# A change to a kernel

A Trainium2 kernel in raw Bass. Each change is traced through the code before it is run; then its result is given, and at the end why.

## The inputs

The reference program's inputs, by name, type and shape:

~~~text
x: float32 [1250, 512]
src: int32 [41250]
dst: int32 [41250]
edge_attr_4: float32 [41250, 4]
edge_attr_8: float32 [41250, 8]
L0_gnn_W_up0: float32 [128, 128]
L0_gnn_W_up1: float32 [128, 128]
L0_gnn_W_mlp1: float32 [8, 64]
L0_gnn_W_mlp2: float32 [64, 64]
L0_gnn_W_mlp3: float32 [64, 64]
L0_gnn_W_mlp4: float32 [64, 512]
L0_gnn_W_out0: float32 [256, 128]
L0_gnn_W_out1: float32 [256, 128]
L0_mix_Wq: float32 [512, 512]
L0_mix_bq: float32 [512]
L0_mix_Wk: float32 [512, 512]
L0_mix_bk: float32 [512]
L0_mix_Wv: float32 [512, 512]
L0_mix_bv: float32 [512]
L0_mix_Wl: float32 [512, 512]
L0_mix_bl: float32 [512]
L0_ffn_ln_g: float32 [512]
L0_ffn_ln_b: float32 [512]
L0_ffn_w_r: float32 [8, 512]
L0_ffn_b_r: float32 [8]
L0_ffn_W1: float32 [8, 512, 2048]
L0_ffn_b1: float32 [8, 2048]
L0_ffn_W2: float32 [8, 2048, 512]
L0_ffn_b2: float32 [8, 512]
L1_gnn_W1: float32 [512, 1024]
L1_gnn_b1: float32 [1024]
L1_gnn_W2: float32 [1024, 512]
L1_gnn_b2: float32 [512]
L1_mix_w_qkv: float32 [512, 1536]
L1_mix_w_out: float32 [512, 512]
L1_mix_b_out: float32 [512]
L1_mix_ln_scale: float32 [512]
L1_ffn_router_w: float32 [11, 512]
L1_ffn_W1: float32 [6, 512, 341]
L1_ffn_b1: float32 [6, 341]
L1_ffn_W2: float32 [6, 341, 512]
L1_ffn_b2: float32 [6, 512]
~~~

## The kernel

This version passes the check below. Parts that the changes do not touch are left out, as marked.

~~~python
import math
from contextlib import ExitStack
import concourse.bass as bass
from concourse import mybir
P = 128
F32 = mybir.dt.float32
BF16 = mybir.dt.bfloat16
F16 = mybir.dt.float16
F32R = mybir.dt.float32r
I32 = mybir.dt.int32
ALU = mybir.AluOpType
ACT = mybir.ActivationFunctionType
AX_X = mybir.AxisListType.X
RMAX = bass.bass_isa.ReduceOp.max
# ... lines 15 to 31 left out
def graph_block_kernel(nc, A, out):
# ... lines 33 to 35 left out
    NP = NT * P
# ... lines 37 to 39 left out
    R = A["edge_attr_8"].shape[1]
# ... lines 41 to 52 left out
    GRAIN, BLOCK, GROUP = 32, 28, 16
    NB = -(-N // BLOCK)
    assert NB % 2 == 1 and (NB - 1) * BLOCK + GRAIN <= NP
# ... lines 56 to 61 left out
    STEPS = BLOCK + 1
# ... lines 63 to 69 left out
    with ctx:
# ... lines 71 to 81 left out
        msg_dram = dram("msg_dram", (NB * BLOCK, QUANTITIES * MUL))
# ... lines 83 to 118 left out
        big_a = sb("big_a", [P, NT * NP])
# ... lines 120 to 212 left out
        node_steps = table_space.take(NT * STEPS).rearrange("p (a n) -> p a n", a=NT)
# ... lines 214 to 232 left out
        hot_step = [edge_space2.take(NT * STEPS).bitcast(BF16).rearrange("p (j a n) -> p j a n", j=2, a=NT) for q in range(HALVES)]
        block_steps = [edge_space2.take(NT * STEPS).rearrange("p (a n) -> p a n", a=NT) for k in range(2)]
        msg_stage = [edge_space2.take(3 * MUL) for k in range(2)]
        adj_stage = [edge_space2.take(NT * STEPS).rearrange("p (a n) -> p a n", a=NT) for k in range(2)]
# ... lines 237 to 243 left out
        halves = [slice(0, HID), slice(HID, 2 * HID)]
# ... lines 245 to 249 left out
        adj_psum = [psum[:, 2 + k, 0:NT * STEPS] for k in range(2)]
# ... lines 251 to 330 left out
        adj_flushed = sem("adj_flushed")
        adj_turned = sem("adj_turned")
        out_stored = sem("out_stored")
        EX = A["L0_ffn_w_r"].shape[0]
# ... lines 335 to 337 left out
        TILES = (TOP * N + EX * P) // P
# ... lines 339 to 392 left out
        adj_T = grid(big_a, 0, NT, NP)
# ... lines 394 to 429 left out
        XN_PIECES = [slice(t * P, min(t + 2, NT) * P) for t in range(0, NT, 2)]
# ... lines 431 to 539 left out
        for n in ("routers", "router_bias", "biases", "expert_b2", "adj_T",
# ... lines 541 to 612 left out
        def block_units(eng, b):
            return eng.value_load(span[0:1, 1, bass.ds(b, 1)], min_val=1, max_val=EDGE_UNITS)
        def expert_bounds(eng, i):
            return [eng.value_load(first_tile_int[0:1, bass.ds(2 * i + k, 1)], min_val=min(k, 1), max_val=TILES - (k < 2))
                    for k in range(3)]
        def step_counter(eng, name):
            step = eng.alloc_register(name)
            eng.reg_mov(step, 0)
            return step
        def next_step(eng, step):
            eng.reg_add(step, step, 1)
            return eng.snap(step, min_val=1, max_val=NB * EDGE_UNITS)
        tile_cols = [slice(t * P, t * P + P) for t in range(NT)]
        comp = [slice(0, MUL)] + [slice(MUL + m, D, 3) for m in range(3)]
# ... lines 627 to 645 left out
        def _(sp):
# ... lines 647 to 714 left out
            last_use = [sp.alloc_register(f"sp_last_use{k}") for k in range(2)]
            def record_load(k, s, x0):
                seen = sp.snap(last_use[k], min_val=0, max_val=NB * EDGE_UNITS)
# ... lines 718 to 722 left out
                sp.dma_start(unit_record[k].rearrange("p (c k) -> p c k", c=2),
                             record_rows[bass.ds(x0, 2 * P), :].rearrange("(c p) k -> p c k", p=P)).then_inc(record_loaded, 16)
                sp.reg_mov(last_use[k], s)
# ... lines 726 to 735 left out
            at = sp.alloc_register("sp_at")
            for k in range(2):
                sp.reg_mov(last_use[k], 0)
            def block_loads(b, k):
                first = sp.value_load(span[0:1, 0, bass.ds(b, 1)], min_val=0, max_val=XPAD - 2 * P)
                sp.reg_mov(at, first)
                with sp.Fori(0, block_units(sp, b)) as u:
                    s = next_step(sp, step)
                    x0 = sp.snap(at, min_val=0, max_val=XPAD - 2 * P)
                    record_load(k, s, x0)
                    for c in range(2):
                        hidden_load(c, s, bass.ds(x0 + c * P, P))
# ... lines 748 to 752 left out
            hidden_load(0, next_step(sp, step), slice(0, P))
            sp.wait_ge(padding_ready, 4)
            for t in range(NT):
                if t == MSG_FIRST:
                    sp.wait_ge(msg_flushed, NB + 2)
                last_block = min((t * P + P - 1) // BLOCK, NB - 1)
# ... lines 759 to 762 left out
            sp.wait_ge(adj_turned, NB + 4)
            sp.dma_start(adj_dram, adj_T).then_inc(adj_stored, 16)
# ... lines 765 to 776 left out
            def expert_weights(a, e, part):
                if part in (1, "1 first", "1 last"):
                    src = A["L0_ffn_W1"][bass.ds(e, 1), :, :] if not isinstance(e, int) else A["L0_ffn_W1"][e:e + 1, :, :]
# ... lines 780 to 784 left out
                else:
                    src = A["L0_ffn_W2"][bass.ds(e, 1), :, :] if not isinstance(e, int) else A["L0_ffn_W2"][e:e + 1, :, :]
# ... lines 787 to 803 left out
            with sp.Fori(0, EX // 2 - 1) as i:
                for a in range(2):
                    end = sp.value_load(first_tile_int[0:1, bass.ds(2 * i + a + 1, 1)], min_val=1, max_val=TILES)
# ... lines 807 to 809 left out
            end = sp.value_load(first_tile_int[0:1, EX - 1:EX], min_val=EX - 1, max_val=TILES - 1)
            sp.wait_ge(chunk_used, end * FC + HID_SLOTS)
            sp.wait_ge(first_loaded, 16 * NT)
            sp.dma_start(adj_in[:, 0:NT // 2, :].bitcast(F32), adj_dram[:, 0:NT // 2, :]).then_inc(loads["adj_T"], 16)
            sp.wait_ge(second_loaded[-1], 32)
            sp.wait_ge(loads["adj_T"], 16)
            sp.dma_start(adj_in[:, NT // 2:, :].bitcast(F32), adj_dram[:, NT // 2:, :]).then_inc(loads["adj_T"], 16)
# ... lines 817 to 850 left out
            filled(sp, ("lastT", NT - 1))
            sp.dma_start(grid(big_a, SHID_END, SW2_FIRST, D), full_chunks[:, 0:SW2_FIRST, :]).then_inc(loads["sw2"], 16)
            for t in range(NT):
                drained(sp, ("down", t))
                sp.dma_start(out[t * P:t * P + rows(t), :], x_rows[0:rows(t), t, :]).then_inc(out_stored, 16)
            sp.wait_ge(out_stored, 16 * NT)
        @block.gpsimd
        def _(pool):
            nc.gpsimd.memset(w_mlp1, 0.0)
            nc.gpsimd.memset(w_mlp2[:, :], 0.0)
            nc.gpsimd.memset(w_mlp3[:, :], 0.0).then_inc(padding_ready, 1)
            nc.gpsimd.memset(ident[:, :], 0.0).then_inc(ident_zeroed, 1)
            nc.gpsimd.memset(x_rows[:, NT - 1, :], 0.0).then_inc(padding_ready, 1)
            def edge_inputs(n):
                if n >= RING:
                    pool.wait_ge(ea_transposed, n + 1)
                rows_of = A["edge_attr_8"]
                if n == TURNS - 1:
                    pool.wait_ge(loads["edge_in"], 16 * (1 + PAD_DMAS))
                    rows_of = edge_in
                at = n * TURN_UNITS * U
                pool.dma_start(ea_slot[n % RING][:, :, :], rows_of[at:at + TURN_UNITS * U, :]
                               .rearrange("(u p j) r -> p u (j r)", p=P, j=J)).then_inc(ea_loaded[n % RING], 16)
            for n in range(RING):
                edge_inputs(n)
            pool.wait_ge(ident_zeroed, 1)
            nc.gpsimd.affine_select(out=ident[:, :], in_=ident[:, :], compare_op=ALU.not_equal, fill=1.0, base=0,
                                    pattern=[[-1, P]], channel_multiplier=1).then_inc(consts_ready, 1)
            nc.gpsimd.memset(zeros16[:, :], 0.0).then_inc(padding_ready, 1)
            nc.gpsimd.iota(iota_nodes[:, :], [[1, NP]], base=0, channel_multiplier=0,
                           allow_small_or_imprecise_dtypes=True)
            nc.gpsimd.iota(block_lo[:, :], [[P, NT]], base=0, channel_multiplier=0,
                           allow_small_or_imprecise_dtypes=True)
            nc.gpsimd.iota(block_base, [[BLOCK, NB]], base=0, channel_multiplier=0, allow_small_or_imprecise_dtypes=True)
            nc.gpsimd.iota(group_id, [[1, GROUP_COLS]], base=0, channel_multiplier=GROUP_COLS,
                           allow_small_or_imprecise_dtypes=True)
            nc.gpsimd.iota(node_steps, [[FAR, NT], [1, STEPS]], base=-1, channel_multiplier=0,
                           allow_small_or_imprecise_dtypes=True)
            nc.gpsimd.memset(dst_groups, 2 ** 20)
            nc.gpsimd.iota(unit_id[:, :], [[0, 1]], base=0, channel_multiplier=1,
                           allow_small_or_imprecise_dtypes=True)
            nc.gpsimd.memset(kv_T[:, :, :], 0.0)
            nc.gpsimd.memset(src_ids, 0)
            nc.gpsimd.memset(ones_col[:, :], 1.0)
            nc.gpsimd.memset(edge_y, 0.0).then_inc(consts_ready, 1)
            pool.wait_ge(consts_ready, 2)
            per_row = GROUP_COLS * GROUP
            pool.dma_start(dst_groups[0:E // per_row, :], A["dst"][0:E // per_row * per_row].rearrange("(p k) -> p k", k=per_row))\
                .then_inc(loads["dst_groups"], 16)
            rest = E % per_row
            if rest:
                pool.dma_start(dst_groups[E // per_row:E // per_row + 1, 0:rest], A["dst"][E - rest:E].rearrange("(p k) -> p k", p=1))\
                    .then_inc(loads["dst_groups"], 16)
            nc.gpsimd.iota(hidden_id[:, :], [[P, SC]], base=0, channel_multiplier=1, allow_small_or_imprecise_dtypes=True)
            nc.gpsimd.tensor_scalar(real_row[:, :], unit_id[:, :], float(rows(NT - 1)), None, ALU.is_lt)
            for n in range(RING, TURNS):
                edge_inputs(n)
                if n == 10:
                    pool.wait_ge(reach_ready, 1)
                    nc.gpsimd.partition_all_reduce(reach_all, reach, P, RMAX).then_inc(reach_max_ready, 1)
                    nc.gpsimd.tensor_tensor(ident16[:, :], ident[:, :], ident[:, :], ALU.mult).then_inc(consts_ready, 1)
            pool.wait_ge(sender_stored, 32)
            pool.wait_ge(span_ready, 1)
            pool.wait_ge(records_ready, 1)
            for layer in (0, 2):
                pool.wait_ge(layer_done[layer], TURNS)
            pool.wait_ge(consts_ready, 3)
            nc.gpsimd.memset(msg_rows[P - GRAIN:P, NT - 1, :], 0.0).then_inc(padding_ready, 1)
            pool.wait_ge(padding_ready, 4)
            step = step_counter(pool, "pool_step")
            def block_gathers(b, k):
                with pool.Fori(0, block_units(pool, b)) as u:
                    s = next_step(pool, step)
                    pool.wait_ge(record_loaded, s * 16 + 16)
                    for q in range(HALVES):
                        pool.wait_ge(products_done, s * 4 + q + 1)
                        pool.wait_ge(adjacency_counted, s * 4 + q + 1)
                        pool.sem_inc(loop_entered, 1)
                        for j in range(2):
                            nc.gpsimd.indirect_dma_start(
# ... lines 931 to 940 stand in the diff
            pool.wait_ge(ident_zeroed, 2)
            for i, parts in enumerate(partitions(SE, SE)):
                for j, part in enumerate(parts):
                    nc.gpsimd.memset(part_weights[:, j, i:i + 1], part / SE)
            nc.gpsimd.affine_select(out=before_me, in_=before_me, compare_op=ALU.is_ge, fill=1.0, base=0,
                                    pattern=[[-1, P]], channel_multiplier=1).then_inc(consts_ready, 1)
            pool.wait_ge(adj_turned, NB + 4)
            for a in range(1, NT):
                nc.gpsimd.tensor_tensor(adj_sum, adj_T[:, 0, :] if a == 1 else adj_sum, adj_T[:, a, :], ALU.add).then_inc(consts_ready, 1)
                pool.wait_ge(consts_ready, 4 + a)
            pool.wait_ge(slots_ready, 1)
            pool.wait_ge(ln_ready[2], NT)
            pool.wait_ge(tokens_zeroed, 16 * len(zero_tiles))
            for k, scattered in enumerate((first_rows_scattered, second_rows_scattered)):
                for t in range(NT):
                    r = rows(t)
                    nc.gpsimd.indirect_dma_start(
                        out=tokens_sorted, out_offset=bass.IndirectOffsetOnAxis(ap=slot_int[0:r, k, t:t + 1], axis=0),
                        in_=hx_rows[0:r, t, :], in_offset=None,
                        bounds_check=(TILES + 2) * P - 1, oob_is_err=False).then_inc(scattered, 16)
                pool.wait_ge(scattered, 16 * NT)
                if k == 0:
                    pool.dma_start(tile_rows, tokens_sorted[0:P, :]).then_inc(tile_loaded, 16)
            pool.wait_ge(tile_transposed, 1)
            pool.dma_start(tile_rows, tokens_sorted[P:2 * P, :]).then_inc(tile_loaded, 16)
            pool.wait_ge(tokens_zeroed, 16 * len(zero_tiles))
            count = pool.value_load(first_tile_int[0:1, EX:EX + 1], min_val=EX, max_val=TILES)
            last = pool.value_load(first_tile_int[0:1, EX - 1:EX], min_val=EX - 1, max_val=TILES - 1)
            def tiles(start, end):
                with pool.Fori(start, end) as t:
                    pool.wait_ge(tile_transposed, t + 2)
                    pool.sem_inc(loop_entered, 1)
                    pool.dma_start(tile_rows, tokens_sorted[bass.ds(t * P + 2 * P, P), :]).then_inc(tile_loaded, 16)
                    pool.wait_ge(tile_out_ready, t + 2)
                    pool.sem_inc(loop_entered, 1)
                    pool.dma_start(mixed_sorted[bass.ds(t * P, P), :], tile_out).then_inc(tile_stored, 16)
                    pool.wait_ge(tile_stored, t * 16 + 16)
                    pool.sem_inc(tile_out_free, 1)
            def results(k):
                for t in range(NT):
                    r = rows(t)
                    nc.gpsimd.indirect_dma_start(
                        out=(second_rows if k else first_rows)[t][0:r, :], out_offset=None, in_=mixed_sorted,
                        in_offset=bass.IndirectOffsetOnAxis(ap=slot_int[0:r, k, t:t + 1], axis=0),
                        bounds_check=TILES * P - 1, oob_is_err=False).then_inc(second_loaded[t // 2] if k else first_loaded, 16)
            tiles(0, last)
            results(0)
            tiles(last, count)
            results(1)
            pool.wait_ge(x_spilled, 16 * (NT // 2) + 16)
            pool.wait_ge(loads["b_out"], 48)
            for t in range(NT):
                drained(pool, ("att", t))
                nc.gpsimd.tensor_tensor(att_rows[:, t, :], att_rows[:, t, :], b_row["bv"][:, :], ALU.mult).then_inc(att_moved, 1)
                pool.wait_ge(att_moved, 2 * t + 1)
                nc.gpsimd.tensor_tensor(x_rows[:, t, :], x_rows[:, t, :], att_rows[:, t, :], ALU.add).then_inc(att_moved, 1)
        @block.scalar
        def _(act):
            def deviations(n, dst=rstd):
                act.wait_ge(stats_ready, n + 1)
                nc.scalar.activation(dst[:, :], meanvar[:, :, 1], ACT.Sqrt).then_inc(std_ready, 1)
            act.wait_ge(padding_ready, 1)
            mlp_loads(act, 1)
            def front(steps):
                for key, k, n in [piece for step in steps for piece in step]:
                    if k < n - 1 or key[0] in ("gram_k", "u", "mix_bias", "mix"):
                        continue
                    full, free = filled(act, key)
                    if key[0] == "wT":
                        nc.scalar.activation(w_T[key[1]][:, key[2], :], full, ACT.Copy).then_inc(free, 1)
                    if key[0] == "xT":
                        nc.scalar.activation(xn_T[:, :, tile_cols[key[1]]], full.rearrange("p (c n) -> p c n", c=C), ACT.Copy)\
                            .then_inc(free, 1)
                    if key[0] == "sender":
                        nc.scalar.activation(sender_rows[:, key[1], :], full, ACT.Copy, scale=MUL ** -0.5).then_inc(free, 1)
                    if key[0] == "gram":
                        nc.scalar.activation(gram[:, key[1], key[1] * P:], full[:, 0:D - key[1] * P], ACT.Copy).then_inc(free, 1)
                    if key[0] == "gramT":
                        nc.scalar.activation(gram[:, key[1], 0:key[1] * P], full[:, 0:key[1] * P], ACT.Copy).then_inc(free, 1)
                    if key[0] == "col_sum":
# ... lines 1021 to 1068 left out
            act.sem_inc(adj_flushed, 2)
# ... lines 1070 to 1072 left out
            units = act.alloc_register("act_units")
            last_unit = [act.alloc_register(f"act_last_unit{k}") for k in range(2)]
            def block_start(b, k):
                act.reg_mov(units, block_units(act, b))
                nc.scalar.activation(block_steps[k], node_steps, ACT.Identity, bias=block_base[:, bass.ds(b, 1)])\
                    .then_inc(block_steps_ready, 1)
            def block_steps_of(b, k):
                act.wait_ge(block_steps_ready, b + 1)
                act.sem_inc(loop_entered, 1)
                with act.Fori(0, act.snap(units, min_val=1, max_val=EDGE_UNITS)) as u:
# ... lines 1083 to 1089 left out
                act.reg_mov(last_unit[k], s)
            def block_flush(i, k):
                s = act.snap(last_unit[k], min_val=1, max_val=NB * EDGE_UNITS)
# ... lines 1093 to 1095 left out
                act.wait_ge(adj_turned, i * 2 + k + 2)
                nc.scalar.activation(adj_stage[k].rearrange("p a n -> p (a n)"), adj_psum[k], ACT.Copy, scale=0.5)\
                    .then_inc(adj_flushed, 1)
            def block_store(b, k):
# ... lines 1100 to 1102 left out
                for g, n in enumerate((3, 2, 2, 3)):
                    act.dma_start(msg_dram[bass.ds(b * BLOCK, BLOCK), at * MUL:(at + n) * MUL],
                                  msg_stage[k][g * GRAIN:g * GRAIN + BLOCK, 0:n * MUL]).then_inc(msg_stored[k], 16)
# ... lines 1106 to 1182 left out
            with act.Fori(0, EX // 2) as i:
                bounds = expert_bounds(act, i)
                for a in range(2):
                    lo, hi = bounds[a:a + 2]
                    with act.Fori(lo, hi) as t:
                        act.wait_ge(ew2_loaded[a], i * 32 + 32)
                        w2_leading(t, a, 0)
                        for f in range(FC):
                            act.wait_ge(up_done, t * FC + f + 1)
                            act.wait_ge(chunk_used, t * FC + f + 1)
                            for dst in (hid, hid_hi):
                                last = nc.scalar.activation(dst[:, f % HID_SLOTS, :], psum[:, f % UP_BANKS, 0:P], ACT.Gelu,
                                                            bias=expert_bias_T[:, bass.ds(i * (2 * FC) + a * FC + f, 1)])
# ... lines 1196 to 1265 left out
            for i, cols in enumerate(XN_PIECES):
                nc.scalar.activation(xn_lo[:, :, cols], xn_T[:, :, cols], ACT.Copy).then_inc(split_hi, 1)
# ... lines 1268 to 1358 left out
        def _(dve):
# ... lines 1360 to 1364 left out
            def layer_norm(part):
# ... lines 1366 to 1378 left out
                if part >= 3:
                    for t in range((part - 3) * NT // 2, (part - 2) * NT // 2):
                        nc.vector.tensor_scalar(ln_rows[:, t, :], x_rows[:, t, :], meanvar[:, t, 0:1], rstd[:, t:t + 1],
                                                ALU.subtract, ALU.mult).then_inc(ln_ready[0], 1)
# ... lines 1383 to 1387 left out
            def spans(part):
                if part == 0:
# ... lines 1390 to 1392 left out
                    nc.vector.tensor_scalar(block_hi, block_base, float(BLOCK - 1), None, ALU.add)
# ... lines 1394 to 1406 left out
                if part == 3:
# ... lines 1408 to 1412 left out
                    per_unit = EU // GROUP
                    settle(nc.vector.tensor_tensor(span_f[:, 1, :], span_f[:, 1, :], span_f[:, 0, :], ALU.subtract))
                    settle(nc.vector.tensor_scalar(span_f[:, 1, :], span_f[:, 1, :], float(per_unit - 1), None, ALU.add))
                    settle(nc.vector.tensor_copy(span_len, span_f[:, 1, :]))
                    nc.vector.tensor_scalar(span_f[:, 2, :], span_f[:, 0, :], float(GROUP // J), None, ALU.mult)
                    settle(nc.vector.tensor_scalar(span[:, 1, :], span_len, int(math.log2(per_unit)), None, ALU.logical_shift_right))
                    nc.vector.tensor_copy(span[:, 0, :], span_f[:, 2, :]).then_inc(span_ready, 1)
            def row_sums(part):
                if part == 0:
                    for c in range(C):
                        drained(dve, ("wT", "Wl", c))
                for t in range(1 + part * NT // 2, min(1 + (part + 1) * NT // 2, NT)):
                    last = nc.vector.tensor_tensor(row_sum, ln_rows[:, 0, :] if t == 1 else row_sum, ln_rows[:, t, :], ALU.add)
                    if t < NT - 1:
                        settle(last)
                    else:
                        last.then_inc(row_sum_ready, 1)
            def records_built(part):
                if part == 0:
                    dve.wait_ge(loads["edge_tables"], 16 * TABLE_DMAS)
                    settle(nc.vector.tensor_scalar(src_low, src_ids, P - 1, None, ALU.bitwise_and))
                    nc.vector.tensor_copy(src_f, src_ids)
                    dve.wait_ge(sender_stored, 32)
                    settle(nc.vector.tensor_copy(records[:, :, Y + 2], src_low))
                if part == 1:
                    nc.vector.tensor_copy(records[:, :, 0:Y], edge_y.rearrange("p (e y) -> p e y", y=Y))
                    nc.vector.tensor_copy(records[:, :, Y], dst_groupf)
                    settle(nc.vector.tensor_copy(records[:, :, REC - 1].bitcast(I32), src_ids))
                if part == 2:
                    settle(nc.vector.tensor_tensor(src_f, records[:, :, Y + 2], src_f, ALU.subtract))
                    settle(nc.vector.tensor_scalar(src_f, src_f, float(FAR // P), 0.5, ALU.mult, ALU.add))
                    nc.vector.tensor_tensor(records[:, :, Y + 1], src_f, records[:, :, Y], ALU.subtract).then_inc(records_ready, 1)
            def front(steps):
                for key, k, n in [piece for step in steps for piece in step]:
                    if key[0] == "mix" and k == 0:
                        t = key[1]
                        settle(nc.vector.tensor_tensor(x_rows[:, t, :], x_rows[:, t, :], mix_bias[:, :], ALU.add))
                    if k < n - 1 or key[0] not in ("gram_k", "u", "mix_bias", "mix"):
                        continue
                    full, free = filled(dve, key)
                    if key == ("gram_k", 0):
                        dve.wait_ge(loads["mix_b"], 64)
                    if key[0] == "gram_k":
                        drained(dve, ("col_sum",))
                        nc.vector.scalar_tensor_tensor(gram_k[:, key[1], :], b_row["bk"][:, :], col_sum[:, key[1]:key[1] + 1], full,
                                                       ALU.mult, ALU.add).then_inc(free, 1)
                    if key[0] == "u":
                        nc.vector.scalar_tensor_tensor(u_row, b_row["bk"][0:1, :], float(N), full[0:1, :], ALU.mult, ALU.add)\
                            .then_inc(free, 1)
                    if key[0] == "mix_bias":
                        nc.vector.tensor_tensor(mix_bias[:, :], full, b_row["bl"][:, :], ALU.add).then_inc(free, 1)
                        drained(dve, ("mix_bias",))
                    if key[0] == "mix":
                        nc.vector.tensor_tensor(x_rows[:, key[1], :], full, x_rows[:, key[1], :], ALU.add).then_inc(free, 1)
            def edge_inputs(n):
                dve.wait_ge(ea_transposed, RING + n + 1)
                if n >= RING:
                    dve.wait_ge(layer_done[0], n - RING + 1)
                nc.vector.tensor_copy(ea_T[n % RING], ea_bank(n)).then_inc(ea_T_ready, 1)
            edge_inputs(0)
            for n in range(TURNS + 1):
                if n + 1 < TURNS:
                    edge_inputs(n + 1)
                if 1 <= n < 6:
                    layer_norm(n - 1)
                if 6 <= n < 9:
                    spans(n - 6)
                if 9 <= n < 11:
                    row_sums(n - 9)
                if n == 11:
                    spans(3)
                if 14 <= n < 17:
                    records_built(n - 14)
                front(front_slots.get((n, 0), []))
                front(front_slots.get((n, 1), []))
                front(front_slots.get((n, 2), []))
            dve.sem_inc(hot_y_ready, 8)
            dve.sem_inc(products_done, 8)
            front(front_slots["rest"])
            dve.wait_ge(records_stored, 16)
# ... lines 1493 to 1504 stand in the diff
                    dve.wait_ge(record_loaded, s * 16 + 16)
                    for q in range(HALVES):
                        dve.wait_ge(scatter_done, s * 4 + q + 1)
                        nodes = iota_nodes[:, bass.ds(b * BLOCK, GRAIN)]
                        for j in range(2):
                            last = nc.vector.scalar_tensor_tensor(hot_y[q][:, j, :, :], nodes.unsqueeze(1).to_broadcast([P, Y, GRAIN]),
                                                                  record[k][q][:, j, Y:Y + 1],
                                                                  record[k][q][:, j, 0:Y].unsqueeze(2).to_broadcast([P, Y, GRAIN]),
                                                                  ALU.is_equal, ALU.mult)
                        last.then_inc(hot_y_ready, 1)
                        dve.wait_ge(gathered[q], s * 32)
                        dve.wait_ge(weights_done, s * 4 + q + 5)
                        w = tile_w[q % 2].rearrange("p j (c u) -> p j c u", c=4)
                        s0 = sent[q][:, :, 0:MUL].unsqueeze(2).to_broadcast([P, 2, 2, MUL])
                        s1 = sent[q][:, :, MUL:D].rearrange("p j (m u) -> p j m u", u=MUL)
                        nc.vector.tensor_tensor(prod[q][:, :, 0:2, :], w[:, :, 0:2, :], s0, ALU.mult)
                        nc.vector.tensor_tensor(prod[q][:, :, 5:8, :], s1, w[:, :, 2:3, :].to_broadcast([P, 2, 3, MUL]), ALU.mult)
                        nc.vector.tensor_tensor(prod[q][:, :, 2:5, :], s1, w[:, :, 3:4, :].to_broadcast([P, 2, 3, MUL]), ALU.mult)\
# ... lines 1523 to 1535 stand in the diff
            nc.vector.tensor_tensor(own, own, ident[:, :].unsqueeze(1).to_broadcast([P, NT - 1, P]), ALU.add)
            nc.vector.tensor_tensor(adj_T[:, NT - 1, (NT - 1) * P:], adj_T[:, NT - 1, (NT - 1) * P:], ident[:, :], ALU.add)\
                .then_inc(adj_turned, 1)
            nc.vector.memset(members_before[:, 0, :], 0.0)
            settle(nc.vector.memset(first_tile[:, 0:1], 0.0))
            drained(dve, ("routersT",))
            nc.vector.tensor_tensor(routers_scaled[:, :, :], routers_T[:, :, 0:EX], ln_g.to_broadcast([P, C, EX]), ALU.mult)\
                .then_inc(routers_ready, 1)
            roots = [1]
            def moments(row, t, twice=False):
                settle(nc.vector.bn_stats(stats[:, t, :], row))
                settle(nc.vector.bn_aggr(meanvar[:, t, :], stats[:, t, :]))
                last = nc.vector.tensor_scalar(ln_pair[:, t, 0:1], meanvar[:, t, 1:2], LN_EPS, None, ALU.add)
                if twice:
                    settle(last)
                    last = nc.vector.scalar_tensor_tensor(ln_pair[:, t, 1:2], ln_pair[:, t, 0:1], LN_EPS, meanvar[:, t, 1:2],
                                                          ALU.mult, ALU.add)
                last.then_inc(stats_ready, 1)
                roots[0] += 1
                return roots[0]
            def inverse_roots(t, number, n=1):
                dve.wait_ge(std_ready, number)
                settle(nc.vector.reciprocal(ln_root[:, t, 0:n], ln_root[:, t, 0:n]))
            dve.wait_ge(loads["router_bias"], 32)
            full, free = filled(dve, ("router_bias",))
            nc.vector.tensor_tensor(router_bias[:, :], full[:, 0:EX], router_bias[:, :], ALU.add).then_inc(free, 1)
            drained(dve, ("router_bias",))
            def add_router_bias(t):
                full, free = filled(dve, ("logits", t))
                nc.vector.tensor_tensor(logits[:, t, :], full[:, 0:EX], router_bias[:, :], ALU.add).then_inc(free, 1)
            def find_experts(t0, t1):
                for t in range(t0, t1):
                    drained(dve, ("logits", t))
                    last = nc.vector.max(top_val[:, t, :], logits[:, t, :])
                settle(last)
                for t in range(t0, t1):
                    last = nc.vector.max_index(top_idx[:, t, :], top_val[:, t, :], logits[:, t, :])
                settle(last)
            def count_members(t0, t1):
                settle(nc.vector.tensor_copy(choice_f[:, :, t0:t1], top_idx[:, t0:t1, 0:TOP].rearrange("p t k -> p k t")))
                ids = iota_nodes[:, 0:EX].unsqueeze(1).to_broadcast([P, t1 - t0, EX])
                for k in range(TOP):
                    last = nc.vector.tensor_tensor(chosen[:, k, t0:t1, :], ids,
                                                   choice_f[:, k, t0:t1].unsqueeze(2).to_broadcast([P, t1 - t0, EX]), ALU.is_equal)
                settle(last)
                settle(nc.vector.tensor_tensor(member[:, t0:t1, :], chosen[:, 0, t0:t1, :], chosen[:, 1, t0:t1, :], ALU.add))
                if t1 == NT:
                    settle(nc.vector.tensor_scalar(member[:, NT - 1, :], member[:, NT - 1, :], real_row[:, :], None, ALU.mult))
                for t in range(t0, t1):
                    counted = nc.vector.tensor_tensor(members_before[:, t + 1, :], members_before[:, t, :], member[:, t, :], ALU.add)
                    if t < NT - 1:
                        settle(counted)
                    else:
                        counted.then_inc(members_ready, 1)
            numbers = {}
            for t in range(NT + 1):
                if t >= 4:
                    add_router_bias(t - 4)
                if t < NT:
                    full, free = filled(dve, ("conv", t))
                    nc.vector.tensor_tensor(x_rows[:, t, 0:MUL], full[:, 0:MUL], x_rows[:, t, 0:MUL], ALU.add)
                    v = x_rows[:, t, MUL:].rearrange("p (u m) -> p m u", m=3)
                    nc.vector.tensor_tensor(v, full[:, MUL:].rearrange("p (m u) -> p m u", m=3), v, ALU.add).then_inc(free, 1)
                    drained(dve, ("conv", t))
                    numbers[t] = moments(x_rows[:, t, :], t, True)
                if t:
                    inverse_roots(t - 1, numbers[t - 1], 2)
                    nc.vector.tensor_scalar(hx_rows[:, t - 1, :], x_rows[:, t - 1, :], meanvar[:, t - 1, 0:1], ln_root[:, t - 1, 1:2],
                                            ALU.subtract, ALU.mult).then_inc(ln_ready[2], 1)
            find_experts(0, NT - 3)
            add_router_bias(NT - 3)
            count_members(0, NT - 3)
            find_experts(NT - 3, NT - 2)
            add_router_bias(NT - 2)
            find_experts(NT - 2, NT - 1)
            count_members(NT - 3, NT - 1)
            add_router_bias(NT - 1)
            find_experts(NT - 1, NT)
            nc.vector.tensor_tensor(gap[:, :], top_val[:, :, 1], top_val[:, :, 0], ALU.subtract).then_inc(gap_ready, 1)
            count_members(NT - 1, NT)
# ... lines 1616 to 1646 left out
            for k in range(TOP):
                settle(nc.vector.tensor_tensor(gate_by_slot[:, k, :], gate[:, k, :], slot_order[:, :], ALU.mult))
                settle(nc.vector.tensor_tensor(slot_sorted[:, 0, :], gate[:, 1 - k, :], slot_order[:, :], ALU.mult))
                settle(nc.vector.tensor_tensor(slot_sorted[:, 0, :], gate[:, 1 - k, :], slot_sorted[:, 0, :], ALU.subtract))
# ... lines 1651 to 1653 left out
            for t in range(NT):
                last = nc.vector.tensor_scalar(x_rows[:, t, :], x_rows[:, t, :], x_scale[:, t:t + 1], x_shift[:, t:t + 1],
                                               ALU.mult, ALU.subtract)
# ... lines 1657 to 1668 left out
            def hidden_rest(t, f):
                dve.wait_ge(gelu_done, t * FC + f + UP_BANKS + 1)
                nc.vector.tensor_tensor(hid_lo[:, f % HID_SLOTS, :], hid[:, f % HID_SLOTS, :], hid_hi[:, f % HID_SLOTS, :].bitcast(F32),
                                        ALU.subtract).then_inc(hid_split, 1)
            def w2_rest(t, a, f):
                w2 = w2_chunk(a, f)
                dve.wait_ge(w2_hi_ready, t * FC + f + 1)
                nc.vector.tensor_tensor(w2_lo[:, f % 2, :], w2, w2_hi[:, f % 2, :].bitcast(F32), ALU.subtract).then_inc(w2_split, 1)
# ... lines 1677 to 1684 left out
            def z_rest(t):
                dve.wait_ge(z_ready, t + 1)
                nc.vector.scalar_tensor_tensor(z_lo[:, t, :], xn2_rows[:, t, :], dinv[:, t:t + 1], z_hi[:, t, :].bitcast(F32),
                                               ALU.mult, ALU.subtract).then_inc(z_split, 1)
# ... lines 1689 to 1705 left out
            for t in range(NT + 1):
# ... lines 1707 to 1710 left out
                if t:
                    u = t - 1
                    inverse_roots(u, numbers[u])
                    nc.vector.tensor_scalar(xn2_rows[:, u, :], x_rows[:, u, :], meanvar[:, u, 0:1], ln_root[:, u, 0:1],
                                            ALU.subtract, ALU.mult).then_inc(ln_ready[3], 1)
# ... lines 1716 to 1718 left out
            def ah_rest(t):
                full, free = filled(dve, ("ahT", t))
                dve.wait_ge(ah_hi_ready, t + 1)
                nc.vector.tensor_tensor(ah_lo[:, :, tile_cols[t]], full.rearrange("p (c n) -> p c n", c=C),
                                        ah_hi[:, :, tile_cols[t]].bitcast(F32), ALU.subtract).then_inc(free, 1)
            def split_rest(key, lo, full, hi):
                dve.wait_ge(split_hi, hi_no[key])
                nc.vector.tensor_tensor(lo, full, hi.bitcast(F32), ALU.subtract).then_inc(split_lo, 1)
            def gw1_rest(f):
                cols = slice(f * P, f * P + P)
                split_rest(("gw1", f), gw1_lo[:, :, cols], gw1[:, :, cols], gw1_hi[f % 2][:, :, :])
# ... lines 1730 to 1743 left out
            for t in range(NT):
                full, free = filled(dve, ("y2", t))
                dve.wait_ge(z_ready, NT + t + 1)
                nc.vector.scalar_tensor_tensor(z2_lo(t), full.rearrange("p (c n) -> p c n", c=C), dinv[:, t:t + 1],
                                               z2_hi[:, t, :].bitcast(F32).rearrange("p (c n) -> p c n", c=C),
                                               ALU.mult, ALU.subtract).then_inc(free, 1)
# ... lines 1750 to 1752 left out
            for t in range(NT):
# ... lines 1754 to 1758 left out
                if t < len(XN_PIECES):
                    cols = XN_PIECES[t]
                    dve.wait_ge(split_hi, hi_no["xn_copy", t])
                    nc.vector.tensor_tensor(xn_lo[:, :, cols], xn_T[:, :, cols], xn_lo[:, :, cols].bitcast(F32), ALU.subtract)\
                        .then_inc(split_lo, 1)
                elif t - len(XN_PIECES) < C:
                    m = t - len(XN_PIECES)
                    cols = slice(D + m * P, D + m * P + P)
                    split_rest(("wk", m), w_qk_lo[:, :, cols], w_qk[:, :, cols], w_k_hi[m])
# ... lines 1768 to 1779 left out
            def queries(t):
                full, free = filled(dve, ("q", t))
                settle(nc.vector.tensor_reduce(q_max[:, :], heads(full), AX_X, ALU.max))
                nc.vector.tensor_tensor(heads(q_rows[:, t, :]), heads(full), q_max[:, :].unsqueeze(2).to_broadcast([P, HEADS, HD]),
                                        ALU.subtract).then_inc(free, 1)
# ... lines 1785 to 1812 left out
            settle(nc.vector.tensor_tensor(m5_lo[:, 0, :], m5_biased, m5_hi[:, 0, :].bitcast(F32), ALU.subtract))
            for c in range(1, C):
                full, free = filled(dve, ("m5", c))
                dve.wait_ge(split_hi, hi_no["m5", c])
                nc.vector.scalar_tensor_tensor(m5_lo[:, c, :], full, k_scale[:, c:c + 1], m5_hi[:, c, :].bitcast(F32),
                                               ALU.mult, ALU.subtract).then_inc(free, 1)
            for t in range(NT):
                full, free = filled(dve, ("qT", t))
                dve.wait_ge(split_hi, hi_no["qT", t])
                nc.vector.tensor_tensor(q_lo[:, :, tile_cols[t]], full.rearrange("p (c n) -> p c n", c=C),
                                        q_hi[:, :, tile_cols[t]].bitcast(F32), ALU.subtract).then_inc(free, 1)
# ... lines 1824 to 1847 left out
            def routing():
                full, free = filled(dve, ("route",))
                settle(nc.vector.tensor_reduce(route_f[:, 0:1], full[0:1, 0:PARTS], AX_X, ALU.max))
                nc.vector.tensor_scalar(route[:, :], full[0:1, 0:PARTS], route_f[:, 0:1], None, ALU.subtract).then_inc(free, 1)
# ... lines 1852 to 1872 left out
            def hidden_weights():
# ... lines 1874 to 1880 left out
                settle(nc.vector.tensor_tensor(past[:, 0:SE, :], past[:, 0:SE, :], past[:, 1:, :], ALU.subtract))
# ... lines 1882 to 1886 left out
            def sw2_rest(g, j):
                r = hidden_rows(j)
                dve.wait_ge(sw2_hi_ready, g * SC + j + 1)
                nc.vector.scalar_tensor_tensor(w2_lo[0:r, j % 2, :], sw2[j][0:r, :], hidden_w[0:r, j:j + 1],
                                               w2_hi[0:r, j % 2, :].bitcast(F32), ALU.mult, ALU.subtract).then_inc(sw2_split, 1)
            for key in ffn_order():
# ... lines 1893 to 1901 left out
                elif key[0] == "up":
# ... lines 1903 to 1905 left out
                    nc.vector.tensor_tensor(shid_lo[0:r, g % 2, j, 0:n], shid_full[0:r, j % SHID_SLOTS, 0:n],
                                            shid_hi[0:r, g % 2, j, 0:n].bitcast(F32), ALU.subtract).then_inc(shid_split, 1)
# ... lines 1908 to 1918 left out
        def _(pe):
# ... lines 1920 to 1942 left out
            def gram_piece(i, k, n):
# ... lines 1944 to 1948 left out
                for t in range(k * NT // n, (k + 1) * NT // n):
                    r = slice(0, rows(t))
# ... lines 1951 to 1982 left out
            def kv_piece(k, n):
# ... lines 1984 to 1989 left out
                for c in range(k * C // n, (k + 1) * C // n):
                    cols = slice(c * P, (c + 1) * P)
                    for i in range(C):
                        nc.tensor.matmul(bank(("kvT",))[:, cols], w_T["Wv"][:, i, cols], gram_k[:, i, cols], start=(i == 0), stop=False)
                    last = nc.tensor.matmul(bank(("kvT",))[:, cols], b_row["bv"][0:1, cols], u_row[:, cols], start=False, stop=True)
# ... lines 1995 to 2056 left out
            def layer_1(n):
# ... lines 2058 to 2062 left out
                for w in range(2):
                    for q in range(2):
                        for k in range(2):
                            part = slice(k * 2 * J * R, (k + 1) * 2 * J * R)
# ... lines 2067 to 2114 left out
            bands = [slice(g * GRAIN, (g + 1) * GRAIN) for g in range(4)]
            step = step_counter(pe, "pe_step")
            def block_work(b, k):
                units = block_units(pe, b)
                pe.wait_ge(msg_flushed, b + 1)
                pe.wait_ge(adj_flushed, b + 1)
                nc.tensor.matmul(msg_psum[k], zeros16[:, 0:P], zeros16[:, 0:3 * MUL], start=True, stop=False, skip_group_check=True)
                nc.tensor.matmul(adj_psum[k], zeros16[:, 0:P], zeros16[:, 0:NT * STEPS], start=True, stop=False, skip_group_check=True)
                with pe.Fori(0, units) as u:
                    s = next_step(pe, step)
                    for q in range(HALVES):
# ... lines 2126 to 2137 left out
                        for j in range(2):
                            p = prod[q][:, j, :, :]
                            def scatter(g, y, cols, of):
                                return nc.tensor.matmul(msg_psum[k].rearrange("p (c u) -> p c u", u=MUL)[bands[g], cols, :],
                                                        hot_y[q][:, j, y, :], p[:, of, :], start=False, stop=True, skip_group_check=True)
                            scatter(3, 0, slice(0, 3), slice(5, 8))
                            scatter(0, 1, slice(0, 2), slice(1, 3))
                            scatter(1, 2, slice(0, 2), slice(1, 4, 2))
                            scatter(2, 3, slice(0, 2), slice(1, 5, 3))
                            last = scatter(0, 0, slice(2, 3), slice(0, 1))
# ... lines 2148 to 2165 left out
            pe.wait_ge(adj_flushed, NB + 2)
# ... lines 2167 to 2278 left out
            count = pe.value_load(first_tile_int[0:1, EX:EX + 1], min_val=EX, max_val=TILES)
            pe.wait_ge(tile_out_ready, count + 1)
            pe.wait_ge(tile_T_ready, count + 1)
            pe.wait_ge(tile_T_half_ready, count + 1)
            open_banks = [claim(pe, ("agg1", t)) for t in range(AGG_OPEN)]
            for s in range(NT):
                if s in (0, NT // 2):
                    pe.wait_ge(loads["adj_T"], 16 + 16 * (s > 0))
# ... lines 2287 to 2375 left out
            for c in range(C):
                for t in range(NT):
                    r = slice(0, rows(t))
# ... lines 2379 to 2468 left out
~~~

## The check

Each version is built for the chip and then run in the instruction-level simulator with its race detector on. The run must end, and the outputs must be finite and agree with the reference within bounds. A version can fail by a data race, a semaphore race, a deadlock, NaN or inf, wrong values, a read of memory that it has not written, or a refusal by the build. The simulator fills memory that was never written with NaN and refuses most reads of bytes that still belong to an earlier tile.

## Change 1, to the kernel above

~~~diff
--- before.py
+++ after.py
@@ -931,10 +931,22 @@
                                 out=sent[q][:, j, :], out_offset=None, in_=sender_table,
                                 in_offset=bass.IndirectOffsetOnAxis(ap=record[k][q][:, j, REC - 1:REC].bitcast(I32), axis=0),
                                 bounds_check=NP - 1, oob_is_err=False).then_inc(gathered[q], 16)
+            col_before = pool.alloc_register("pool_col_before")
+            pool.reg_mov(col_before, 0)
+            pool.wait_ge(adj_turned, 2)
+            def adjacency_turned(k, count, cols):
+                pool.wait_ge(adj_flushed, count)
+                nc.gpsimd.tensor_tensor(adj_T[:, :, cols], adj_stage[k][:, :, 1:], adj_stage[k][:, :, 0:STEPS - 1], ALU.subtract)\
+                    .then_inc(adj_turned, 1)
             with pool.Fori(0, NB // 2) as i:
-                for k in range(2):
-                    block_gathers(i * 2 + k, k)
+                block_gathers(i * 2, 0)
+                adjacency_turned(1, i * 2 + 2, bass.ds(pool.snap(col_before, min_val=0, max_val=(NB - 2) * BLOCK), BLOCK))
+                block_gathers(i * 2 + 1, 1)
+                adjacency_turned(0, i * 2 + 3, bass.ds(i * (2 * BLOCK), BLOCK))
+                pool.reg_mov(col_before, i * (2 * BLOCK) + BLOCK)
             block_gathers(NB - 1, 0)
+            adjacency_turned(1, NB + 1, slice((NB - 2) * BLOCK, (NB - 1) * BLOCK))
+            adjacency_turned(0, NB + 2, slice((NB - 1) * BLOCK, NB * BLOCK))
             nc.gpsimd.memset(bias_rows, 0.0).then_inc(padding_ready, 1)
             nc.gpsimd.memset(part_weights, 0.0)
             nc.gpsimd.memset(before_me, 0.0).then_inc(ident_zeroed, 1)
@@ -1493,12 +1505,6 @@
             settle(nc.vector.memset(adj_stage[1], 0.0))
             dve.sem_inc(adj_turned, 2)
             step = step_counter(dve, "dve_step_no")
-            col_before = dve.alloc_register("dve_col_before")
-            dve.reg_mov(col_before, 0)
-            def adjacency_turned(k, count, cols):
-                dve.wait_ge(adj_flushed, count)
-                nc.vector.tensor_tensor(adj_T[:, :, cols], adj_stage[k][:, :, 1:], adj_stage[k][:, :, 0:STEPS - 1], ALU.subtract)\
-                    .then_inc(adj_turned, 1)
             def block_work(b, k):
                 with dve.Fori(0, block_units(dve, b)) as u:
                     s = next_step(dve, step)
@@ -1523,13 +1529,9 @@
                             .then_inc(products_done, 1)
             with dve.Fori(0, NB // 2) as i:
                 block_work(i * 2, 0)
-                adjacency_turned(1, i * 2 + 2, bass.ds(dve.snap(col_before, min_val=0, max_val=(NB - 2) * BLOCK), BLOCK))
                 block_work(i * 2 + 1, 1)
-                adjacency_turned(0, i * 2 + 3, bass.ds(i * (2 * BLOCK), BLOCK))
-                dve.reg_mov(col_before, i * (2 * BLOCK) + BLOCK)
             block_work(NB - 1, 0)
-            adjacency_turned(1, NB + 1, slice((NB - 2) * BLOCK, (NB - 1) * BLOCK))
-            adjacency_turned(0, NB + 2, slice((NB - 1) * BLOCK, NB * BLOCK))
+            dve.wait_ge(adj_turned, 2 + NB)
             settle(nc.vector.memset(adj_T[:, :, NB * BLOCK:], 0.0))
             dve.wait_ge(adj_turned, 2 + NB + 1)
             own = big_a[:, 0:(NT - 1) * (NP + P)].rearrange("p (t n) -> p t n", n=NP + P)[:, :, 0:P]
~~~

### Trace

1. Hunks in order.
 - Pool, before the block loop: register `col_before`, `pool.wait_ge(adj_turned, 2)`, and `adjacency_turned`, which reads `adj_stage[k]`, writes `adj_T` (in `big_a`), waits on `adj_flushed` and increments `adj_turned`.
 - Pool, in and after the loop: one turn after each block's gathers and two after the last block, ahead of the `bias_rows` memset.
 - Vector: the register and the function go.
 - Vector, loop and tail: the calls go, and `dve.wait_ge(adj_turned, 2 + NB)` comes before the padding memset of `adj_T`.

2. Counts of `adj_turned`. The vector engine adds 2 by `dve.sem_inc(adj_turned, 2)`. The Pool loop has NB // 2 trips of two turns, which is NB - 1 for odd NB, and two more follow, so NB + 1. The total is NB + 3, which is what the kept `dve.wait_ge(adj_turned, 2 + NB + 1)` asks for. The diagonal add then gives NB + 4, the value awaited by `sp.wait_ge(adj_turned, NB + 4)` and by Pool before `adj_sum`. All counts meet.

3. Can different increments meet one wait? The first two come from the vector engine, and Pool adds nothing until it has seen 2. The last one is issued by the vector engine after it has seen NB + 3. In between only Pool increments. The handovers are ordered, so no count is ambiguous.

4. Indices. `STEPS` is 29, so `adj_stage[k][:, :, 1:]` and `[:, :, 0:STEPS - 1]` are both [128, NT, 28], matching 28 columns. Trip 0: turn 1 has k = 1, `col_before` = 0, columns 0..27; turn 2 has k = 0, columns 0..27 for block 0; `col_before` becomes 28. Trip 1: stage 1 with block 1 goes to 28..55, stage 0 with block 2 to 56..83, and `col_before` becomes 84. Trip 2 puts block 3 at 84. The tail puts block NB - 2 from stage 1 and block NB - 1 from stage 0 in their places. Each block's columns agree with its stage.

5. Does turn 1 read unwritten bytes? Its stage 1 is zeroed by `settle(nc.vector.memset(adj_stage[1], 0.0))` before `dve.sem_inc(adj_turned, 2)`. The increment is a sequencer operation, but the settle ahead of it waits for the memset, and Pool waits for 2. Its `adj_flushed` wait is 2, given by `act.sem_inc(adj_flushed, 2)`. The read is covered.

6. Stage reuse. ACT writes stage k after `act.wait_ge(adj_turned, i * 2 + k + 2)`. Block 0 needs 2 and writes stage 0, not yet read. Block 1 needs 3, so turn 1 has finished reading stage 1. Block 2 needs 4, so turn 2 has finished reading stage 0. Pool's increments ride on the instructions, and the Trainium skill's GPSIMD page says such an instruction completes only when all eight cores have drained their writes. In the other direction turn 2 waits for `adj_flushed` 3, which is block 0's flush. Both directions are held.

7. Deadlock: Pool now stops after the gathers of block b until `adj_flushed` is b + 2, which is the flush of block b - 1. That flush needs block b - 1's scatters and so its gathers, which Pool issued earlier. If ACT first goes through block b's units, those need block b's gathers, also already issued. The vector engine used to stop at the same value before its block b + 1 work, so the flush of b - 1 cannot need any product of block b + 1. A gather of block b + 1 serves only that block's work. PE at block b + 1 waits for `adj_flushed` b + 2 as well, and that flush itself waits for `adj_turned` b + 1, supplied by the turn after block b - 1's gathers. No ring appears. ACT's loop order is left out, so this rests on the removed vector wait.

8. The start: Pool waits for `adj_turned` 2 before any gather. The vector engine reaches the increment after `records_stored` and the front work, which ask for Pool instructions issued earlier (`records_ready` is the vector engine's own). `padding_ready` 4 is reached by the five increments ahead of the loop. Later Pool memsets that raise `padding_ready` and `ident_zeroed` are delayed until the last flush; no printed wait before that flush asks for these values.

9. Operand legality. All three operands are SBUF; `adj_stage` is the SBUF copy of `adj_psum`, so the bar on PSUM for GPSIMD is not touched. Pool already runs `tensor_tensor` on `adj_T` slices for `adj_sum`. Three-dimensional patterns with a register offset remain, with `pool.snap` replacing `dve.snap` on Pool's own register.

10. Turns 1 and 2 both write columns 0..27 on Pool: is that ordered? No semaphore carries turn 1's completion to turn 2: block 0's flush waits only for `adj_turned` 2. The Trainium skill warns that consecutive Pool instructions are no barrier between cores, but its hazard is a read of partitions that a different core wrote. Here core k writes partitions 16k to 16k + 15 in both turns and starts the second after finishing its share of the first, so the later write stays later. Turn 2 also reads nothing from turn 1. On the chip this is ordered per core; whether the detector grants same-engine write order is not shown, so a risk remains.

11. The vector tail. The padding memset writes columns from NB * BLOCK, which no turn touches, so even the pending last turn does not meet it. `own` is read and written after NB + 3, hence after every turn, and the memset is settled. Pool's `adj_sum` reads after NB + 4.

12. Earlier users of `big_a`: the turns no longer follow the vector stream directly. Pool has `layer_done` at TURNS for layers 0 and 2, `adj_turned` 2 (all vector front work, including mixes read out of PE) and `adj_flushed` 2 from ACT. What `big_a` held earlier is left out; the printed waits cover the three engines' front work.

13. Weighing: counts, columns, stage handovers and operand rules close. The riskiest new access is Pool's write of `adj_T` columns 0..27 in turn 2 over turn 1, closed by each core serving its own partitions in order rather than by a semaphore. A data race reported there is the leading alternative; a hang through the left-out ACT order comes next. The forecast is a pass, held with moderate confidence.

Verdict before the run: it passes the check (chance of passing: 64 in 100).

### Result

The version failed with a data race.

~~~text
RaceCondition: Single-core race (core 0)
WRITE(big_a) without proper synchronization with prior op WRITE(big_a) which is Pool instruction #62, but this WRITE is only synchronized with Pool instructions through #53.
Prior Instruction I-835 :  PL TensorTensor out=[dt.float32@big_a_set:R[Pool_tmp_838][[12800, 128], [1280, 10], [1, 28]]] in=[dt.float32@wide_set+8559:[[10240, 128], [29, 10], [1, 28]], dt.float32@wide_set+8558:[[10240, 128], [29, 10], [1, 28]]] op=AluOpType.subtract  update:S[adj_turned]++1
Current Instruction I-919 :  PL TensorTensor out=[dt.float32@big_a_set:R[Pool_tmp_924][[12800, 128], [1280, 10], [1, 28]]] in=[dt.float32@wide_set+8269:[[10240, 128], [29, 10], [1, 28]], dt.float32@wide_set+8268:[[10240, 128], [29, 10], [1, 28]]] op=AluOpType.subtract  update:S[adj_turned]++1
~~~

## Trying a fix

Step 10 names this pair and leaves it open: I-835, instruction #62, is turn 1 from stage 1; I-919 is turn 2, synchronised only through #53. Both write columns 0..27. At every call `count` equals the `adj_turned` total before that turn, so waiting for it covers all turns.

~~~diff
--- before.py
+++ after.py
@@ -937,4 +937,5 @@
             def adjacency_turned(k, count, cols):
                 pool.wait_ge(adj_flushed, count)
+                pool.wait_ge(adj_turned, count)
                 nc.gpsimd.tensor_tensor(adj_T[:, :, cols], adj_stage[k][:, :, 1:], adj_stage[k][:, :, 0:STEPS - 1], ALU.subtract)\
                     .then_inc(adj_turned, 1)
~~~

Turn 1 of trip 0 waits for 2, already there; turn 2 waits for 3, which turn 1's completion gives, so the second write of columns 0..27 is ordered. The tail asks for NB + 1 and NB + 2, both reached by earlier turns, so no deadlock follows and totals stay the same. The remaining risk is a second race, in left-out users of `big_a` or the stages, that relied on the vector engine's order. Chance of passing: 82 in 100.

The patched version passed the check.

The pass confirms that a wait for the preceding turn's completion is enough; the patched version was not run on a chip. It is a real wait and cures the pair, though it holds every turn while only trip 0's two turns write the same columns. Starting `col_before` at `(NB - 2) * BLOCK` was another place, not run.

## Why change 1 failed

The checker does not take program order on Pool as ordering two writes of the same bytes: a semaphore, directly or through other engines, or an explicit drain has to order the second after the first's completion. Before the change the vector engine made both writes; what ordered them there for the checker is not shown.

On a chip both writes start at partition 0, and by the GPSIMD page each core finishes its own share first, so harm is unlikely.

The trace in hindsight. Step 10 found the very pair and left it open, since whether the detector grants same-engine write order "is not shown". Step 13 then called the pair closed by each core's own order, and so took the chip's per-core order for the checker's.

The printed Pool code hints otherwise. `nc.gpsimd.memset(part_weights, 0.0)` and the later `nc.gpsimd.memset(part_weights[:, j, i:i + 1], part / SE)` are two Pool writes of the same bytes, with `pool.wait_ge(ident_zeroed, 2)` between them.

Two smaller slips: step 8 counts five `padding_ready` increments before the gathers, but Pool's printed lines there give four (`w_mlp3`, `x_rows`, `zeros16`, `msg_rows`). Step 7 credits `adj_turned` b + 1 to the turn after block b - 1's gathers; that turn gives b + 2, and the one after block b - 2 gives b + 1. Neither changes the verdict.

To carry over. When writes move from the vector engine to Pool, list every pair of Pool instructions that touch the same bytes, at least one of them writing, first-trip overlaps included, and require a semaphore, directly or through other engines, or an explicit drain that orders the second after the first's completion, since this checker does not take Pool's program order as enough.
